# A change to a kernel

A Trainium2 kernel in raw Bass. Each change is traced through the code before it is run; then its result is given, and at the end why.

## The inputs

The reference program's inputs, by name, type and shape:

~~~text
x: float32 [2, 512, 144]
cond_1152: float32 [2, 144]
L0_cond_W_qkv: float32 [144, 432]
L0_cond_b_qkv: float32 [432]
L0_cond_W_proj: float32 [144, 144]
L0_cond_b_proj: float32 [144]
L0_cond_W_fc1: float32 [144, 576]
L0_cond_b_fc1: float32 [576]
L0_cond_W_fc2: float32 [576, 144]
L0_cond_b_fc2: float32 [144]
L0_cond_W_ada: float32 [144, 864]
L0_cond_b_ada: float32 [864]
L1_cond_qkv_w: float32 [144, 432]
L1_cond_qkv_b: float32 [432]
L1_cond_proj_w: float32 [144, 144]
L1_cond_proj_b: float32 [144]
L1_cond_fc1_w: float32 [144, 576]
L1_cond_fc1_b: float32 [576]
L1_cond_fc2_w: float32 [576, 144]
L1_cond_fc2_b: float32 [144]
L1_cond_ada_w: float32 [144, 864]
L1_cond_ada_b: float32 [864]
L2_cond_P: float32 [144, 64]
L2_cond_W: float32 [2016, 144]
L2_cond_b: float32 [2016]
L3_cond_w_adaln: float32 [144, 864]
L3_cond_b_adaln: float32 [864]
L3_cond_w_qkv: float32 [144, 432]
L3_cond_b_qkv: float32 [432]
L3_cond_w_proj: float32 [144, 144]
L3_cond_b_proj: float32 [144]
L3_cond_w_gate: float32 [144, 4]
L3_cond_w1: float32 [4, 144, 576]
L3_cond_b1: float32 [4, 576]
L3_cond_w2: float32 [4, 576, 144]
L3_cond_b2: float32 [4, 144]
~~~

## The kernel

This version passes the check below. Parts that the changes do not touch are left out, as marked.

~~~python
from contextlib import ExitStack
import concourse.bass as bass
from concourse import mybir
from concourse.alu_op_type import AluOpType as ALU
F32 = mybir.dt.float32
F32R = mybir.dt.float32r
ACT = mybir.ActivationFunctionType
AX = mybir.AxisListType
RED = bass.bass_isa.ReduceOp
B, L, C = 2, 512, 144
T = B * L // 128
H, D = 16, 9
FF = 4 * C
E = 4
NL = 3
TAIL = C - 128
ROT = 64
GR = 4
NG = H // GR
# ... lines 20 to 22 left out
COLS = [W1C + FF, W1C + FF, W1C + E * FF + E]
GC = W1C + E * FF
NSQ = 16
TAYLOR = 12
EXPM_BANK = 5
MASKS_ON_ACT = 3
SCORES_AFTER = 6
# ... lines 30 to 36 stand in the diff
def row_steps(n, m, at=ROW_AT):
    step, off = divmod(m - at, ROW_PERIOD)
    return [FIRST_ROWS + step] if n == 0 and off == 0 and 0 <= step < ROWS_IN_ATTENTION else []
def expm_steps(j):
    each = -(-(TAYLOR + NSQ) // (T + 1))
    return range(each * j, min(each * (j + 1), TAYLOR + NSQ))
def build(nc, t, out):
    with ExitStack() as ctx:
        def sb(name, shape, dt=F32):
            return ctx.enter_context(nc.sbuf_tensor(name, shape, dt))
        def sem(name):
            return ctx.enter_context(nc.semaphore(name))
        psum = ctx.enter_context(nc.psum_tensor("psum", [128, 8, 512], F32))
# ... lines 50 to 63 left out
        Vh = ws[:, 0:4096].rearrange("p (t h d) -> p t h d", t=T, h=H)
# ... lines 65 to 71 left out
        G = sb("G", [128, B, 5, 512])
        Gf = G[:].rearrange("p b m q -> p (b m q)")
        adaA = [Gf[:, 2368 * s:2368 * s + 1184] for s in range(2)]
        adaB = [Gf[0:17, 2368 * s + 1184:2368 * s + 2368] for s in range(2)]
        skA, skB = ws[:, 0:4096], ws[0:17, 4096:8192]
        hq = Gf[:, 0:T * 3 * C].rearrange("p (t c) -> p t c", t=T)
        prod = [ws[:, k * H * H * D:(k + 1) * H * H * D] for k in range(3)]
        hden = ws[:, 6912:6912 + T * H].rearrange("p (t h) -> p t h", t=T)
        hmax = ws[:, 7040:7040 + 2 * H].rearrange("p (t h) -> p t h", t=2)
# ... lines 81 to 93 left out
        srepB = sb("srepB", [17, B, 128])
# ... lines 95 to 101 left out
        sgn = sb("sgn", [ROT, ROT])
        thr = sb("thr", [128, NSQ])
        eye2 = sb("eye2", [128, 2 * ROT])
        skew = sb("skew", [128, ROT])
        skp = sb("skp", [128, 2, ROT])
        n1 = sb("n1", [128, 2])
        sq = sb("sq", [128, 3, NSQ])
        Rm = sb("Rm", [128, 2, ROT])
        Rk = sb("Rk", [128, 2, ROT])
        QA = sb("QA", [128, 2, C])
        vrow = sb("vrow", [128, C])
        vsq = sb("vsq", [128, C])
        qs = sb("qs", [128, 8])
# ... lines 115 to 122 left out
        hS = tBf.rearrange("p (n h k) -> p n h k", n=4, h=H)
# ... lines 124 to 132 left out
        den = sb("den", [128, T])
        filled = [sem(f"bank{k}_filled") for k in range(8)]
        drained = [sem(f"bank{k}_drained") for k in range(8)]
        const_in = sem("const_in")
        ada_in = [sem(f"ada{n}_in") for n in range(NL)]
# ... lines 138 to 162 left out
        dots_done = sem("dots_done")
        reflector_done = sem("reflector_done")
        basis_updated = sem("basis_updated")
        var_done = sem("var_done")
        rstd_done = sem("rstd_done")
        kept_done = sem("kept_done")
        ut_done = sem("ut_done")
# ... lines 170 to 175 stand in the diff
        head_norm = sem("head_norm")
        lg_ready = sem("lg_ready")
        stored = sem("stored")
        dve_step = sem("dve_step")
        pool_step = sem("pool_step")
        ada_h = [t[f"ada{n}"] for n in range(NL)]
        block = ctx.enter_context(nc.Block())
        use = {}
        uses = [0] * 8
        def full(eng, job):
            k, n = use[job]
            eng.wait_ge(filled[k], n)
            return psum[:, k, :]
# ... lines 189 to 197 left out
        @block.tensor
        def _(pe):
            def claim(job, k):
                if uses[k]:
                    pe.wait_ge(drained[k], uses[k])
                uses[k] += 1
                use[job] = (k, uses[k])
# ... lines 205 to 225 stand in the diff
                    claim("skew", 5)
                o = psum[:, 5, :]
                for j in range(ROT // 8 * part, ROT // 8 * (part + 1)):
                    pe.matmul(o[0:ROT, 2 * j:2 * j + 2], skA[:, j * ROT:(j + 1) * ROT], cA[:, 3, :], start=True, stop=False)
                    last = tail_mm(o[0:ROT, 2 * j:2 * j + 2], skB[:, j * ROT:(j + 1) * ROT], cB[:, 3, :])
                if part == 7:
                    last.then_inc(filled[5], 1)
            def exponential(k):
                if k == 0:
                    pe.wait_ge(rm_init, 1)
                o = claim(("expm", k), EXPM_BANK)
                if k:
                    evacuated(pe, ("expm", k - 1))
                for b in range(B):
                    rows = slice(64 * b, 64 * b + 64)
                    for s in range(2):
                        left = skp[rows, s, :] if k < TAYLOR else Rm[rows, 1 - s, :]
                        last = pe.matmul(o[rows, s * ROT:(s + 1) * ROT], left, Rm[rows, s, :], start=True, stop=True)
                last.then_inc(filled[EXPM_BANK], 1)
            def reflect_row(i):
                if i:
                    pe.wait_ge(basis_updated, i)
                o = claim(("house", i), 7)
                pe.matmul(o[:, 0:C - i], ident[0:ROT, i:i + 1].broadcast_to([ROT, 128]), QA[0:ROT, 0, i:C],
                          start=True, stop=True).then_inc(filled[7], 1)
            def subspace_map():
                pe.wait_ge(basis_updated, ROT)
                o = claim("UT", 6)
                pe.transpose(o[0:ROT, 0:64], QA[64:128, 0, 0:ROT], ident[64:128, 64:128])
                pe.transpose(o[0:ROT, 64:C], QA[0:80, 1, 0:ROT], ident[0:80, 0:80]).then_inc(filled[6], 1)
                pe.wait_ge(ut_done, 1)
                pe.wait_ge(rm_less_one, 1)
                o = claim("RU", 6)
                for b in range(B):
                    rows = slice(64 * b, 64 * b + 64)
                    last = pe.matmul(o[rows, 0:C], Rm[rows, 1, :], UTx[rows, 0:C], start=True, stop=True)
                last.then_inc(filled[6], 1)
                evacuated(pe, "RU")
                for b in range(B):
                    o = claim(("MA", b), 6)
                    rows = slice(64 * b, 64 * b + 64)
                    pe.matmul(o[:, 0:C], UTx[rows, 0:128], RU[rows, :], start=True, stop=True)
                    pe.matmul(o[0:96, C:2 * C], UTx[rows, 128:224], RU[rows, :], start=True, stop=True).then_inc(filled[6], 1)
            pe.wait_ge(const_in, 16 * 7)
            pe.wait_ge(silu_done, 1)
            def to_features(s):
                for half in range(2):
                    pe.wait_ge(xe_dup, 2 * (2 * s + half + 1))
                    o = claim(("tA", s, half), 2 * half)
                    for j in range(4):
                        last = pe.transpose(o[:, j * 128:(j + 1) * 128], xe[:, 4 * half + j, 0:128], ident[:])
                    last.then_inc(filled[2 * half], 1)
                    o = claim(("tB", s, half), 2 * half + 1)
                    for j in range(4):
                        last = pe.transpose(o[0:96, j * 128:(j + 1) * 128], xe[:, 4 * half + j, 128:224], ident[:])
                    last.then_inc(filled[2 * half + 1], 1)
            for i in range(FIRST_ROWS):
                if i == 0:
                    pe.wait_ge(basis_in, 16)
                    pe.wait_ge(const_in, 16 * 7)
# ... lines 286 to 302 stand in the diff
            def token_major(name, s, wa, wb, width, banks):
                for pair in range(T // 2):
                    if pair % 2 == 0:
                        ready(s, pair // 2)
                    k = banks[pair % len(banks)]
                    o = claim((*name, pair), k)
                    for j in range(2):
                        tok = slice((2 * pair + j) * 128, (2 * pair + j + 1) * 128)
                        pe.matmul(o[:, j * width:(j + 1) * width], tA[:, tok], wa(pair // 2), start=True, stop=False)
                        last = tail_mm(o[:, j * width:(j + 1) * width], tB[:, tok], wb(pair // 2))
                    last.then_inc(filled[k], 1)
            def st_mm(n, i, kb, half):
                if kb == 0 and half == 0:
                    evacuated(pe, ("mt", n, i))
                claim(("st", n, i, kb, half), 2 * half)
                for s in range(2):
                    last = pe.matmul(psum[:, 2 * half + s, :], km[:, i % 3, 2 * s + half, kb * 128:(kb + 1) * 128],
                                     q2[:, i % 2, :], start=True, stop=True)
                last.then_inc(filled[2 * half], 1)
            def pv_mm(n, i, kb):
                if kb == 0:
                    claim(("pv", n, i), 6)
# ... lines 325 to 327 left out
                for c in range(GR):
                    pr, s = c % 2, c // 2
                    last = pe.matmul(psum[32 * c:32 * c + 32, 6, :], Vh[:, (i // NG) * 4 + kb, (i % NG) * GR + c, :],
                                     Pb[:, (unit + pr) % 4, s, :], start=(kb == 0), stop=(kb == 3))
                if kb == 3:
                    last.then_inc(filled[6], 1)
            def mx_mm(n, i, qt, j):
                for c in ((0, 2, 1, 3)[j],):
                    k = 4 + j % 2
                    o = claim(("mx", n, i, qt, c), k)
                    pe.matmul(o, q1[:, i % 2, qt * 128:(qt + 1) * 128], km[:, i % 3, c, :],
                              start=True, stop=True).then_inc(filled[k], 1)
                    for step in row_steps(n, (i * 4 + qt) * 4 + j):
                        reflect_row(step)
            def mt_mm(n, i):
                pe.wait_ge(mt_done, 2 * (n // 2 * 8 + i + 1))
                o = claim(("mt", n, i), 7)
                for qt in range(4):
                    last = pe.transpose(o[:, qt * 128:(qt + 1) * 128], mt[:, i % 2, qt * 128:(qt + 1) * 128], ident[:])
                last.then_inc(filled[7], 1)
            def ot_mm(n, i):
                evacuated(pe, ("pv", n, i))
                o = claim(("ot", n, i), 7)
                for qt in range(4):
                    last = pe.transpose(o[:, qt * 128:(qt + 1) * 128], oT[:, i % 2, qt * 128:(qt + 1) * 128], ident[:])
                last.then_inc(filled[7], 1)
            def hidden(n, e, b, s):
                ready(s, b)
                for m, (c0, w) in enumerate(MC):
                    k = m % 4
                    o = claim(("f1", n, e, b, m), k)
                    c = W1C + e * FF + c0
                    pe.matmul(o[0:w, :], WAs[n][:, c:c + w], tA[:, b * L:(b + 1) * L], start=True, stop=False)
                    tail_mm(o[0:w, :], WBs[n][:, c:c + w], tB[:, b * L:(b + 1) * L]).then_inc(filled[k], 1)
            def back(n, e, b):
                for m in range(1, 5):
                    evacuated(pe, ("f1", n, e, b, m))
                for pair in range(2):
                    k = 4 + (2 * b + pair) % 4
                    o = claim(("f2", n, e, 2 * b + pair), k)
                    for j in range(2):
                        tok = slice((2 * pair + j) * 128, (2 * pair + j + 1) * 128)
                        for m, (c0, w) in enumerate(MC):
                            w += m == 4
                            last = pe.matmul(o[:, j * C:(j + 1) * C], G[0:w, b, m, tok], W2s[n][0:w, e, m, :],
                                             start=(m == 0), stop=(m == 4))
                    last.then_inc(filled[k], 1)
            def qk_mm(n, s, i, part):
                b, g = divmod(i, NG)
                o = claim(("qk", n, i, part), 7)
                c = (QC, KC)[part] + g * 128
                pe.matmul(o, WAs[n][:, c:c + 128], tA[:, b * L:(b + 1) * L], start=True, stop=False)
                tail_mm(o, WBs[n][:, c:c + 128], tB[:, b * L:(b + 1) * L]).then_inc(filled[7], 1)
            def attention_mm(n, s):
# ... lines 382 to 388 left out
                for u in range(UNITS + SCORES_AFTER + 2):
                    g, part = divmod(u, 4)
                    maxima, scores, values = unit_of(u), unit_of(u - SCORES_AFTER), unit_of(u - SCORES_AFTER - 1)
                    if maxima and part == 0:
# ... lines 393 to 395 left out
                    for half in range(2):
# ... lines 397 to 400 left out
                        if half == 0:
                            if values:
                                pv_mm(n, *values)
                            if part == 0 and 0 <= g - 3 < B * NG:
                                ot_mm(n, g - 3)
                        elif part == 0 and 0 <= g - 1 < B * NG:
                            mt_mm(n, g - 1)
                        elif part in (1, 2) and g + 1 < B * NG:
                            qk_mm(n, s, g + 1, part == 1)
# ... lines 410 to 412 left out
            for n in range(NL):
# ... lines 414 to 418 left out
                if n == 1:
                    for j in range(T):
                        b, v = divmod(j, 4)
                        if v == 0:
                            ready(s, b)
                        o = claim(("hqkv", j), j)
                        tok = slice(j * 128, (j + 1) * 128)
                        pe.matmul(o[:, 0:3 * C], tA[:, tok], WAs[n][:, 0:3 * C], start=True, stop=False)
# ... lines 427 to 436 stand in the diff
                to_features(s + 1)
                token_major(("proj", n), s + 1, lambda b, n=n: WAs[n][:, PC:PC + C], lambda b, n=n: WBs[n][:, PC:PC + C], C, [4, 5, 6, 7])
                to_features(s + 2)
                if n == NL - 1:
                    o = claim("logits", 7)
                    for tt in range(T):
                        ready(s + 2, tt // 4)
                        tok = slice(tt * 128, (tt + 1) * 128)
                        pe.matmul(o[:, tt * E:(tt + 1) * E], tA[:, tok], WAs[n][:, GC:GC + E], start=True, stop=False)
                        last = tail_mm(o[:, tt * E:(tt + 1) * E], tB[:, tok], WBs[n][:, GC:GC + E])
                    last.then_inc(filled[7], 1)
# ... lines 448 to 461 left out
        def _(sp):
# ... lines 463 to 466 left out
            def vectors(n):
                sp.dma_start(adaA[n % 2], ada_h[n][0:128, :]).then_inc(ada_in[n], 16)
                sp.dma_start(adaB[n % 2], ada_h[n][128:145, :]).then_inc(ada_in[n], 16)
# ... lines 470 to 486 left out
            for b in range(B):
                evacuated(sp, ("gate", 0, b))
# ... lines 489 to 502 left out
        def _(dve):
            steps = [0]
            def then(ins):
                steps[0] += 1
                ins.then_inc(dve_step, 1)
                dve.wait_ge(dve_step, steps[0])
# ... lines 509 to 520 left out
            dve.tensor_scalar(cA[:, 2, :], cA[:, 1, :], 1.0, None, ALU.add)
            then(dve.tensor_scalar(cB[:, 2, :], cB[:, 1, :], 1.0, None, ALU.add))
            dve.reciprocal(cA[:, 2, :], cA[:, 2, :])
            then(dve.reciprocal(cB[:, 2, :], cB[:, 2, :]))
            dve.tensor_tensor(cA[:, 3, :], cA[:, 0, :], cA[:, 2, :], ALU.mult)
            then(dve.tensor_tensor(cB[:, 2, :], cB[:, 0, :], cB[:, 2, :], ALU.mult))
            then(dve.tensor_scalar(cB[:, 3, :], cB[:, 2, :], silu_fix[:, 0:1], silu_fix[:, 1:2], ALU.mult, ALU.add))
            dve.tensor_copy(srepA[:], cA[:, 3, :].unsqueeze(2).broadcast_to([128, B, 128]))
            dve.tensor_copy(srepB[:], cB[:, 3, :].unsqueeze(2).broadcast_to([17, B, 128])).then_inc(silu_done, 1)
            def ada_vectors(n):
                v = full(dve, ("ada", n))[:, 0:16].rearrange("p (k a b) -> p k a b", k=4, a=2)
                for kind in range(4):
                    dve.tensor_scalar(mod[:, n, kind, 0, :], v[:, kind, 0, :], float(kind % 2), None, ALU.add)
                    ins = dve.tensor_scalar(mod[0:96, n, kind, 1, :], v[0:96, kind, 1, :], float(kind % 2), None, ALU.add)
                ins.then_inc(empty(("ada", n)), 1)
            def gate_vectors(n):
                for b in range(B):
                    o = full(dve, ("gate", n, b))
                    dve.tensor_copy(gates[:, n, b, :], o[:, 0:2 * C]).then_inc(empty(("gate", n, b)), 1)
            def generators():
                dve.wait_ge(sgn_in, 32)
                o = full(dve, "skew")
                for b in range(B):
                    ins = dve.tensor_tensor(skew[64 * b:64 * b + 64, :], o[0:ROT, b:2 * ROT:2], sgn[:], ALU.mult)
                ins.then_inc(empty("skew"), 1)
                evacuated(dve, "skew")
                dve.tensor_reduce(n1[:, 0:1], skew[:], AX.X, ALU.add, apply_absolute_value=True).then_inc(rowsum, 1)
            def exponential_start():
                dve.wait_ge(norm_max, 1)
                then(dve.tensor_tensor(sq[:, 0], n1[:, 1:2].broadcast_to([128, NSQ]), thr[:], ALU.is_gt))
                dve.tensor_scalar(sq[:, 1], sq[:, 0], -1.0, 1.0, ALU.mult, ALU.add)
                then(dve.tensor_scalar(sq[:, 2], sq[:, 0], -0.5, 1.0, ALU.mult, ALU.add))
                w = NSQ
                while w > 1:
                    w //= 2
                    then(dve.tensor_tensor(sq[:, 2, 0:w], sq[:, 2, 0:w], sq[:, 2, w:2 * w], ALU.mult))
                then(dve.tensor_scalar(skp[:, 1, :], skew[:], sq[:, 2, 0:1], None, ALU.mult))
                dve.tensor_scalar(skp[:, 0, :], skp[:, 1, :], -1.0, None, ALU.mult)
                dve.tensor_copy(Rm_flat, eye2[:]).then_inc(rm_init, 1)
            def exponential(k):
                job = ("expm", k)
                if k >= TAYLOR:
                    sk = k - TAYLOR
                    if k == TAYLOR:
                        evacuated(dve, ("expm", k - 1))
                    dve.tensor_scalar(Rk_flat, Rm_flat, sq[:, 1, sk:sk + 1], None, ALU.mult).then_inc(kept_done, 1)
                o = full(dve, job)[:, 0:2 * ROT]
                if k < TAYLOR:
                    dve.scalar_tensor_tensor(Rm_flat, o, 1.0 / (TAYLOR - k), eye2[:], ALU.mult, ALU.add).then_inc(empty(job), 1)
                else:
                    dve.wait_ge(kept_done, sk + 1)
                    dve.scalar_tensor_tensor(Rm_flat, o, sq[:, 0, sk:sk + 1], Rk_flat, ALU.mult, ALU.add).then_inc(empty(job), 1)
                if k >= TAYLOR:
                    evacuated(dve, job)
            def exponential_end():
                dve.tensor_tensor(Rm_flat, Rm_flat, eye2[:], ALU.subtract).then_inc(rm_less_one, 1)
            def reflect_dots(i):
                dve.wait_ge(vrow_ready, i + 1)
                if i:
                    dve.wait_ge(basis_updated, i)
                for c in range(2):
                    ins = dve.tensor_tensor_reduce(out=junk[:, c, i:C], in0=QA[:, c, i:C], in1=vrow[:, i:C], scale=1.0,
                                                   scalar=0.0, op0=ALU.mult, op1=ALU.add, accum_out=dots[:, c:c + 1])
                ins.then_inc(dots_done, 1)
# ... lines 585 to 590 stand in the diff
                for c in range(2):
                    ins = dve.scalar_tensor_tensor(QA[:, c, i:C], vrow[:, i:C], ucol[:, c:c + 1], QA[:, c, i:C], ALU.mult, ALU.add)
                ins.then_inc(basis_updated, 1)
            def subspace_map():
                o = full(dve, "UT")
                dve.tensor_copy(UTx[0:64, 0:C], o[0:ROT, 0:C])
                dve.tensor_copy(UTx[64:128, 0:C], o[0:ROT, 0:C]).then_inc(empty("UT"), 1)
# ... lines 598 to 603 left out
                for b in range(B):
# ... lines 605 to 610 left out
                    dve.tensor_tensor(MB[64:96, b, :], MBf[64:96, b, :], MB[64:96, b, :].bitcast(F32), ALU.subtract).then_inc(m_done, 1)
            norms = [0]
            def layernorm(s):
                for tt in range(T):
                    ins = dve.bn_stats(stats[:, tt, :], x[:, tt, :])
                then(ins)
                for tt in range(T):
                    ins = dve.bn_aggr(mv[:, tt, :], stats[:, tt, :])
                then(ins)
                dve.tensor_scalar(vare[:], mv[:, :, 1], EPS, None, ALU.add).then_inc(var_done, 1)
                norms[0] += 1
                dve.wait_ge(rstd_done, norms[0])
                for tt in range(T):
                    dve.tensor_scalar(xe[:, tt, 0:C], x[:, tt, :], mv[:, tt, 0:1], rstd[:, tt:tt + 1],
                                      ALU.subtract, ALU.mult).then_inc(xe_nat, 1)
            def mains(s, n, kind):
                for half in range(2):
# ... lines 628 to 630 left out
                    if kind is None:
                        ins = dve.tensor_copy(dst, o)
                    else:
                        ins = dve.tensor_scalar(dst, o, mod[:, n, kind + 1, 0, half:half + 1],
                                                mod[:, n, kind, 0, half:half + 1], ALU.mult, ALU.add)
                    ins.then_inc(empty(job), 1)
            def low_tail_weights(n):
                dve.wait_ge(raw_in[n], 16)
                dve.wait_ge(wb_high, n + 1)
                dve.tensor_tensor(WBs[n][64:96, 0:COLS[n]], raws[n][64:96, 0:COLS[n]],
                                  WBs[n][64:96, 0:COLS[n]].bitcast(F32), ALU.subtract).then_inc(wb_done, 1)
            for i in range(FIRST_ROWS):
# ... lines 643 to 663 stand in the diff
            dve.memset(G[64:65, :, 4, :], 1.0).then_inc(preset, 1)
            sent = [0]
            def gated(name, n, which):
                for pair in range(T // 2):
                    job = (*name, pair)
                    o = full(dve, job)
                    if sent[0] >= 4:
                        dve.wait_ge(x_done, sent[0] - 3)
                    gt = gates[:, n, pair // 2, which * C:(which + 1) * C].unsqueeze(1).broadcast_to([128, 2, C])
                    dve.tensor_tensor(tmp[:, sent[0] % 4, :].rearrange("p (j c) -> p j c", j=2),
                                      o[:, 0:2 * C].rearrange("p (j c) -> p j c", j=2), gt, ALU.mult).then_inc(empty(job), 1)
                    sent[0] += 1
            def normalised(n, i):
# ... lines 677 to 679 left out
                then(dve.reciprocal(rden[:], o[:, D::32]))
                heads = o.rearrange("p (q c d) -> p q c d", q=4, c=GR)
                dst = xe[:, 4 * b:4 * b + 4, g * GR * D:(g + 1) * GR * D].rearrange("p q (c d) -> p q c d", c=GR)
                rd = rden[:].rearrange("p (q c) -> p q c", q=4)
                for qt in range(4):
                    ins = dve.tensor_tensor(dst[:, qt], heads[:, qt, :, 0:D], rd[:, qt].unsqueeze(2).broadcast_to([128, GR, D]), ALU.mult)
                ins.then_inc(empty(job), 1)
            def split(n, i, part):
                job = ("qk", n, i, part)
                o = full(dve, job)
                unit = n // 2 * 8 + i
                dve.wait_ge(hi_done, 2 * unit + 2 - part)
                if part == 1 and unit:
                    dve.wait_ge(km_act, MASKS_ON_ACT * unit)
                    dve.wait_ge(km_pool, (GR - MASKS_ON_ACT) * unit)
                dve.scalar_tensor_tensor(k_tmp[:] if part else q1[:, i % 2, :], hi_tmp[:, part, :].bitcast(F32),
                                         neg_lo[:, part:part + 1], o, ALU.mult, ALU.add).then_inc(empty(job), 1)
            def attention(n):
                split(n, 0, 1)
                split(n, 0, 0)
                for u in range(UNITS + SCORES_AFTER + 2):
                    g, part = divmod(u, 4)
                    maxima = unit_of(u)
                    for j, c in enumerate((0, 2, 1, 3)):
                        if maxima:
                            job = ("mx", n, g, part, c)
                            o = full(dve, job)
                            dve.tensor_reduce(nmx[:, g % 2, part * 4 + c:part * 4 + c + 1], o, AX.X, ALU.max,
                                              negate=True).then_inc(empty(job), 1)
                            for step in row_steps(n, 4 * u + j, DOTS_AT):
                                reflect_dots(step)
                            for step in row_steps(n, 4 * u + j, UPDATE_AT):
                                reflect_update(step)
                        if j == 0 and part in (2, 3) and g + 1 < B * NG:
                            split(n, g + 1, part == 2)
                        if j == 1 and part == 0 and 0 <= g - 3 < B * NG:
                            normalised(n, g - 3)
                    if part == 0 and 0 <= g - 1 < B * NG:
                        job = ("mt", n, g - 1)
                        o = full(dve, job)
                        dve.tensor_tensor(q2[:, (g - 1) % 2, :], q1[:, (g - 1) % 2, :].bitcast(F32), o, ALU.add).then_inc(empty(job), 1)
                normalised(n, B * NG - 1)
# ... lines 722 to 760 stand in the diff
                for b in range(B):
                    dst = xe[:, 4 * b:4 * b + 4, 0:C]
                    for u in range(4):
                        for hh in range(4):
                            fr, to = slice(32 * u, 32 * u + 32), slice(32 * hh, 32 * hh + 32)
                            src = hO[fr, 4 * b:4 * b + 4, :].rearrange("p v (g h d) -> p h g v d", h=4, d=D)[:, hh]
                            rd = hden[fr, 4 * b:4 * b + 4, :].rearrange("p v (g h) -> p h g v", h=4)[:, hh]
                            d = dst[to, :, 4 * u * D:4 * (u + 1) * D].rearrange("p g (v d) -> p g v d", v=4)
                            ins = dve.tensor_tensor(d, src, rd.unsqueeze(3).broadcast_to([32, 4, 4, D]), ALU.mult)
# ... lines 770 to 773 left out
            for n in range(NL):
# ... lines 775 to 791 left out
                else:
# ... lines 793 to 795 left out
                    then(dve.tensor_reduce(m1[:], lg[:], AX.X, ALU.max))
                    other = lg[:].unsqueeze(2).broadcast_to([128, T, E, E])
                    own = lg[:].unsqueeze(3).broadcast_to([128, T, E, E])
                    dve.tensor_tensor(ahead, other, own, ALU.is_gt)
                    then(dve.tensor_tensor(tied, other, own, ALU.is_equal))
                    then(dve.tensor_tensor(tied, tied, tri[:].unsqueeze(1).broadcast_to([128, T, E, E]), ALU.mult))
                    then(dve.tensor_tensor(ahead, ahead, tied, ALU.add))
                    then(dve.tensor_reduce(cnt[:, 0], ahead, AX.X, ALU.add))
                    then(dve.tensor_scalar(cnt[:, 0], cnt[:, 0], 1.5, None, ALU.is_lt))
                    dve.tensor_tensor(cw[:], lg[:], m1[:].unsqueeze(2).broadcast_to([128, T, E]), ALU.subtract).then_inc(lg_ready, 1)
                    dve.wait_ge(lg_exp, 1)
                    then(dve.tensor_tensor(cw[:], cnt[:, 1], cnt[:, 0], ALU.mult))
                    then(dve.tensor_reduce(den[:], cw[:], AX.X, ALU.add))
                    then(dve.reciprocal(den[:], den[:]))
                    then(dve.tensor_tensor(cw[:], cw[:], den[:].unsqueeze(2).broadcast_to([128, T, E]), ALU.mult))
                    for e in range(E):
                        for pair in range(T // 2):
                            job = ("f2", n, e, pair)
                            o = full(dve, job)
                            for j in range(2):
                                tt = 2 * pair + j
                                if e == 0:
                                    ins = dve.tensor_scalar(acc[:, tt, :], o[:, j * C:(j + 1) * C], cw[:, tt, e:e + 1], None, ALU.mult)
                                else:
                                    ins = dve.scalar_tensor_tensor(acc[:, tt, :], o[:, j * C:(j + 1) * C], cw[:, tt, e:e + 1],
                                                                   acc[:, tt, :], ALU.mult, ALU.add)
                            ins.then_inc(empty(job), 1)
                            evacuated(dve, job)
                            if e == E - 1:
                                gt = gates[:, n, pair // 2, C:2 * C].unsqueeze(1).broadcast_to([128, 2, C])
                                xs, ac = x[:, 2 * pair:2 * pair + 2, :], acc[:, 2 * pair:2 * pair + 2, :]
                                then(dve.tensor_tensor(ac, ac, gt, ALU.mult))
                                dve.tensor_tensor(xs, xs, ac, ALU.add).then_inc(x_final, 1)
                if n == 1:
# ... lines 830 to 833 left out
                    for pair in range(T // 2):
# ... lines 835 to 837 left out
                        ins = dve.tensor_tensor(xs, xs, o[:, 0:2 * C], ALU.add).then_inc(empty(job), 1)
                    evacuated(dve, job)
        @block.scalar
        def _(act):
# ... lines 842 to 844 left out
            def reflect_row(i):
# ... lines 846 to 849 left out
                act.activation(vrow[:, i:C], o[:, 0:C - i], ACT.Copy).then_inc(vrow_ready, 1)
                act.activation(vsq[:, i:C], o[:, 0:C - i], ACT.Square, bias=tiny[:], accum_out=qs[:, 0:1]).then_inc(empty(job), 1)
            def tails(s, n, kind):
                for half in range(2):
                    job = ("tB", s, half)
                    o = full(act, job)
                    for dst, rows in ((tB, slice(0, 96)), (tBf, slice(32, 64))):
                        d, r = by_quarters(dst[rows, half * L:(half + 1) * L], s), in_order(o[rows, :], s)
                        if kind is None:
                            ins = act.activation(d, r, ACT.Copy)
                        else:
                            ins = act.activation(d, r, ACT.Identity, scale=mod[rows, n, kind + 1, 1, half:half + 1],
                                                 bias=mod[rows, n, kind, 1, half:half + 1])
                    ins.then_inc(empty(job), 1)
            def out_copy(n, i):
                job = ("pv", n, i)
                act.activation(oT[:, i % 2, :], full(act, job), ACT.Copy).then_inc(empty(job), 1)
            def high(n, i, part):
                job = ("qk", n, i, part)
                o = full(act, job)
                if i:
                    evacuated(act, ("qk", n, i - 1, part))
                act.activation(hi_tmp[:, part, :], o, ACT.Copy).then_inc(hi_done, 1)
# ... lines 873 to 876 left out
            def attention(n):
# ... lines 878 to 885 left out
                for u in range(UNITS + SCORES_AFTER + 2):
                    g, part = divmod(u, 4)
                    scores = unit_of(u - SCORES_AFTER)
                    for pr in range(2):
                        if scores:
# ... lines 891 to 893 left out
                            act.activation(Pb[:, buf], psum[:, 2 * pr:2 * pr + 2, :], ACT.Exp,
                                           scale=float(D) ** -0.5).then_inc(empty(job), 1)
# ... lines 896 to 898 left out
                        if pr == 0 and part == 2 and g + 1 < B * NG:
                            masks(n, g + 1)
                    if part == 2 and 0 <= (u - 10) // 4 < B * NG:
                        out_copy(n, (u - 10) // 4)
                    if part in (1, 2) and g + 1 < B * NG:
                        high(n, g + 1, part == 1)
            def heads():
# ... lines 906 to 908 left out
                reflect_row(HEADS_ROW)
                for j in range(T):
                    act.wait_ge(hs_done, j + 1)
                    act.activation(hS[:, j % 4], hS[:, j % 4], ACT.Exp, scale=float(D) ** -0.5).then_inc(hp_done, 1)
                    for i in (HEADS_ROW + 2 * j + 1, HEADS_ROW + 2 * j + 2):
                        if i < ROT:
# ... lines 915 to 919 left out
            for i in range(FIRST_ROWS):
                reflect_row(i)
                if i == 3:
                    evacuated(act, ("ada", 0))
# ... lines 924 to 927 left out
            for n in range(NL):
                s = [0, 3, 7][n]
                if n:
                    evacuated(act, ("ada", n))
# ... lines 932 to 953 left out
        def _(pool):
            raised = {}
            def signal(ins, s):
                raised[s.name] = raised.get(s.name, 0) + 1
                ins.then_inc(s, 1)
                pool.wait_ge(s, raised[s.name])
            halves = [0]
            def tail_copies(half, job=None):
# ... lines 962 to 969 left out
                for k in range(1, 3):
                    at = 128 + 32 * k
                    signal(pool.tensor_copy(rows[:, :, at:at + TAIL], rows[:, :, 128:C]), xe_dup)
            def tail_lows(s):
                for half in range(2):
                    evacuated(pool, ("tB", s, half))
                    cols = slice(half * L, (half + 1) * L)
                    signal(pool.tensor_tensor(tB[32:64, cols], tBf[32:64, cols], tB[32:64, cols].bitcast(F32),
                                       ALU.subtract), tB_done)
            def add_to_x(name):
                for pair in range(T // 2):
                    evacuated(pool, (*name, pair))
                    xs = x[:, 2 * pair:2 * pair + 2, :].rearrange("p t c -> p (t c)")
                    signal(pool.tensor_tensor(xs, xs, tmp[:, pair % 4, :], ALU.add), x_done)
            def max_rows(n, i):
# ... lines 985 to 987 left out
                signal(pool.tensor_copy(mhi[:, i % 2, :], m), pool_step)
                signal(pool.tensor_copy(mt[:, i % 2, 27::32], mhi[:, i % 2, :].bitcast(F32)), mt_done)
                signal(pool.tensor_tensor(mt[:, i % 2, 28::32], m, mhi[:, i % 2, :].bitcast(F32), ALU.subtract), mt_done)
            norms = [0]
            def rstds():
                norms[0] += 1
                pool.wait_ge(var_done, norms[0])
                signal(pool.tensor_tensor(rstd[:], vare[:], power[:, 0:T], ALU.pow), rstd_done)
            def masks(n, i):
# ... lines 997 to 1000 left out
                for c in range(MASKS_ON_ACT, GR):
                    signal(pool.tensor_scalar(km[:, i % 3, c, :], k_tmp[:], neg_lo[:, 2 + c:3 + c], None, ALU.mult), km_pool)
            def attention(n):
                masks(n, 0)
                for u in range(UNITS + 1):
                    g, part = divmod(u, 4)
                    if part == 0 and g:
                        max_rows(n, g - 1)
                    if part == 2 and g + 1 < B * NG:
                        masks(n, g + 1)
                    for m in range(4):
                        for step in row_steps(n, 4 * u + m, DOTS_AT):
                            reflector(step)
                    if u == 28:
                        tail_copies(0, ("ot", n, 3))
                tail_copies(1, ("ot", n, 7))
            def heads():
                def products(j, half):
# ... lines 1019 to 1025 stand in the diff
                    signal(pool.tensor_tensor(pj, q[:, hh].unsqueeze(2).broadcast_to([128, H // 2, H, D]),
                                              k.unsqueeze(1).broadcast_to([128, H // 2, H, D]), ALU.mult), hprod_done)
                for j in range(2):
                    products(j, 0)
                    products(j, 1)
                for j in range(T):
                    reflector(HEADS_ROW + 2 * j)
                    if j + 2 < T:
                        products(j + 2, 0)
                    reflector(HEADS_ROW + 2 * j + 1)
                    if j + 2 < T:
                        products(j + 2, 1)
# ... lines 1038 to 1044 stand in the diff
                    pool.wait_ge(basis_updated, i)
# ... lines 1046 to 1055 stand in the diff
                    rstds()
                    for half in range(2):
                        tail_copies(half)
                if i == 4:
                    tail_lows(0)
                if i == 12:
                    pool.wait_ge(rowsum, 1)
                    signal(pool.partition_all_reduce(n1[:, 1:2], n1[:, 0:1], 128, RED.max), norm_max)
# ... lines 1064 to 1086 left out
def constants():
# ... lines 1088 to 1091 left out
    neg_lo[:, 0] = np.where((r >= D) & (r < 2 * D), -1, 0)
    neg_lo[:, 1] = np.where((r >= 2 * D) & (r < 3 * D), -1, 0)
# ... lines 1094 to 1098 left out
    tri = np.broadcast_to(np.tril(np.ones((E, E), np.float32), -1), (128, E, E))
    thr = np.broadcast_to(2.0 ** np.arange(NSQ, dtype=np.float32), (128, NSQ))
    sgn = np.triu(np.ones((ROT, ROT), np.float32), 1) - np.tril(np.ones((ROT, ROT), np.float32), -1)
    eye2 = np.tile(np.eye(ROT, dtype=np.float32), (2, 2))
    return {"ident": ident, "neg_lo": neg_lo, "silu_fix": silu_fix, "tri": tri, "thr": thr, "sgn": sgn, "eye2": eye2}
def lay_out(v):
# ... lines 1105 to 1124 left out
    def qkv(w):
        q, k, vv = (w[:, j * C:(j + 1) * C].reshape(-1, H, D) for j in range(3))
        oq = np.zeros((w.shape[0], H, 32), np.float32)
        ok = np.zeros((w.shape[0], H, 32), np.float32)
        for j in range(3):
            oq[:, :, j * D:(j + 1) * D] = q
            ok[:, :, j * D:(j + 1) * D] = k
        ok[C, :, 27:29] = 1
        ov = np.zeros((w.shape[0], H, D + 1), np.float32)
        ov[:, :, :D] = vv
        ov[C, :, D] = 1
# ... lines 1136 to 1149 left out
    for n, ((wq, bq, wp, bp, wa, ba), (w1, b1, w2, b2)) in enumerate(zip(names, ffs)):
# ... lines 1151 to 1165 left out
        a[f"ada{n}"] = np.concatenate([cols_tail3(six[k]) for k in (0, 1, 3, 4)] + [six[2], six[5]], 1)
    iu, ju = np.triu_indices(ROT, 1)
    sk = np.zeros((145, ROT, ROT), np.float32)
# ... lines 1169 to 1173 left out
    aug[:ROT] = f["L2_cond_P"].T
    aug[ROT:ROT + C] = np.eye(C, dtype=np.float32)
    a["aug"] = aug.reshape(2, 128, C).transpose(1, 0, 2)
    return {k: np.ascontiguousarray(z) for k, z in a.items()}
def kernel(**inputs):
# ... lines 1179 to 1182 left out
    t = {k: nc.dram_tensor(f"in_{k}", z.shape, F32, kind="ExternalInput").ap() for k, z in arrays.items()}
    out = nc.dram_tensor("x_out", (B * L, C), F32, kind="ExternalOutput").ap()
# ... lines 1185 to 1187 left out
~~~

## The check

Each version is built for the chip and then run in the instruction-level simulator with its race detector on. The run must end, and the outputs must be finite and agree with the reference within bounds. A version can fail by a data race, a semaphore race, a deadlock, NaN or inf, wrong values, a read of memory that it has not written, or a refusal by the build. The simulator fills memory that was never written with NaN and refuses most reads of bytes that still belong to an earlier tile.

## Change 1, to the kernel above

~~~diff
--- before.py
+++ after.py
@@ -30,7 +30,7 @@
 UNITS = 4 * B * NG
 def unit_of(v):
     return divmod(v, 4) if 0 <= v < UNITS else None
-ROW_PERIOD, ROW_AT, DOTS_AT, UPDATE_AT = 4, 2, 3, 5
+ROW_PERIOD, ROW_AT, DOTS_AT, UPDATE_AT = 6, 2, 3, 7
 ROWS_IN_ATTENTION = (8 * 16 - UPDATE_AT - 1) // ROW_PERIOD + 1
 FIRST_ROWS = ROT - ROWS_IN_ATTENTION - 2 * T
 HEADS_ROW = ROT - 2 * T
@@ -170,6 +170,7 @@
         m_done = sem("m_done")
         lg_exp = sem("lg_exp")
         hprod_done = sem("hprod_done")
+        hsum_done = sem("hsum_done")
         hs_done = sem("hs_done")
         hp_done = sem("hp_done")
         ho_done = sem("ho_done")
@@ -205,21 +206,25 @@
                 return psum[:, k, :]
             def tail_mm(o, lhsT, rhs, stop=True):
                 return pe.matmul(o, lhsT, rhs, start=False, stop=stop)
-            def ada_vectors(n):
-                pe.wait_ge(ada_in[n], 32)
-                o = claim(("ada", n), 6)
-                for kind in range(4):
+            def ada_vectors(n, part):
+                if part == 0:
+                    pe.wait_ge(ada_in[n], 32)
+                    claim(("ada", n), 6)
+                o = psum[:, 6, :]
+                for kind in (2 * part, 2 * part + 1):
                     for ab, (c0, m) in enumerate(((0, 128), (128, 96))):
                         at = (kind * 2 + ab) * B
                         c = kind * 224 + c0
                         pe.matmul(o[0:m, at:at + B], adaA[n % 2][:, c:c + m], cA[:, 3, :], start=True, stop=False)
                         last = tail_mm(o[0:m, at:at + B], adaB[n % 2][:, c:c + m], cB[:, 3, :])
-                last.then_inc(filled[6], 1)
+                if part == 1:
+                    last.then_inc(filled[6], 1)
             def gate_vectors(n):
                 for b in range(B):
-                    o = claim(("gate", n, b), 6)
+                    k = 6 - 2 * b
+                    o = claim(("gate", n, b), k)
                     pe.matmul(o[:, 0:2 * C], srepA[:, b, :], adaA[n % 2][:, 896:1184], start=True, stop=False)
-                    tail_mm(o[:, 0:2 * C], srepB[:, b, :], adaB[n % 2][:, 896:1184]).then_inc(filled[6], 1)
+                    tail_mm(o[:, 0:2 * C], srepB[:, b, :], adaB[n % 2][:, 896:1184]).then_inc(filled[k], 1)
             def generators(part):
                 if part == 0:
                     pe.wait_ge(skew_in, 32)
@@ -286,17 +291,19 @@
                 reflect_row(i)
                 if i == 0:
                     pe.wait_ge(silu_done, 1)
-                    ada_vectors(0)
-                if i == 1:
+                if i < 2:
+                    ada_vectors(0, i)
+                if i == 2:
                     gate_vectors(0)
                 if i == 3:
                     to_features(0)
                 if 4 <= i < 12:
                     generators(i - 4)
-                if i in (12, 14):
-                    ada_vectors(i // 2 - 5)
-                if i in (13, 15):
-                    gate_vectors(i // 2 - 5)
+                for n in (1, 2):
+                    if i in (9 + 3 * n, 10 + 3 * n):
+                        ada_vectors(n, i - 9 - 3 * n)
+                    if i == 11 + 3 * n:
+                        gate_vectors(n)
             def ready(s, half):
                 evacuated(pe, ("tA", s, half))
                 pe.wait_ge(tB_done, 2 * s + half + 1)
@@ -427,10 +434,13 @@
                         tail_mm(o[:, 0:3 * C], tB[:, tok], WBs[n][:, 0:3 * C]).then_inc(filled[j], 1)
                     reflect_row(HEADS_ROW)
                     for j in range(T + 1):
-                        for i in (HEADS_ROW + 2 * j + 1, HEADS_ROW + 2 * j + 2):
-                            if i < ROT:
+                        for part in range(3):
+                            for k in expm_steps(j)[part:part + 1]:
+                                exponential(k)
+                            i = HEADS_ROW + 2 * j + 1 + part
+                            if part < 2 and i < ROT:
                                 reflect_row(i)
-                        for k in expm_steps(j):
+                        for k in expm_steps(j)[3:]:
                             exponential(k)
                 else:
                     attention_mm(n, s)
@@ -585,6 +595,9 @@
             def reflect_update(i):
                 dve.wait_ge(reflector_done, i + 1)
                 beta, den = qs[:, 3:4], qs[:, 4:5]
+                alpha = vrow[:, i:i + 1]
+                then(dve.tensor_scalar(den, alpha, beta, qs[:, 0:1], ALU.mult, ALU.subtract))
+                dve.tensor_scalar(alpha, alpha, beta, None, ALU.subtract)
                 dve.reciprocal(den, den)
                 then(dve.scalar_tensor_tensor(ucol[:], QA[:, :, i], beta, dots[:], ALU.mult, ALU.subtract))
                 then(dve.tensor_scalar(ucol[:], ucol[:], den, -1.0, ALU.mult, ALU.mult))
@@ -643,21 +656,22 @@
                 if i == 0:
                     dve.wait_ge(basis_in, 16)
                 reflect_dots(i)
-                if i == 1:
+                if i == 2:
                     ada_vectors(0)
-                    gate_vectors(0)
-                if i == 2:
                     dve.wait_ge(x_in, 16)
                     layernorm(0)
+                if i == 3:
+                    gate_vectors(0)
                 if i == 4:
                     mains(0, 0, 0)
                 if i == 6:
                     low_tail_weights(0)
                 if i == 12:
                     generators()
-                if i in (13, 15):
-                    ada_vectors((i - 11) // 2)
-                    gate_vectors((i - 11) // 2)
+                for n in (1, 2):
+                    if i == 11 + 3 * n:
+                        ada_vectors(n)
+                        gate_vectors(n)
                 if i == 14:
                     dve.memset(ws[:, 0:4096], 0.0).then_inc(preset, 1)
                 reflect_update(i)
@@ -722,39 +736,46 @@
                 dve.wait_ge(empty(("ot", n, B * NG - 1)), use[("ot", n, B * NG - 1)][1])
             def heads():
                 exponential_start()
+                def exponentials(j, part):
+                    for k in expm_steps(j)[part:part + 1]:
+                        exponential(k)
                 for j in range(T + 1):
                     first, second = HEADS_ROW + 2 * j, HEADS_ROW + 2 * j + 1
                     if j < T:
                         reflect_dots(first)
-                    if j < T:
                         S = hS[:, j % 4]
                         dve.wait_ge(hprod_done, 2 * (j + 1))
                         if j >= 4:
                             dve.wait_ge(ho_done, j - 3)
-                        then(dve.tensor_reduce(S, prod[j % 2].rearrange("p (h k d) -> p h k d", h=H, k=H), AX.X, ALU.add))
+                        dve.tensor_reduce(S, prod[j % 2].rearrange("p (h k d) -> p h k d", h=H, k=H), AX.X, ALU.add).then_inc(hsum_done, 1)
+                    exponentials(j, 0)
+                    if j < T:
+                        reflect_update(first)
+                        dve.wait_ge(hsum_done, j + 1)
                         then(dve.tensor_reduce(hmax[:, j % 2], S, AX.X, ALU.max))
                         dve.tensor_tensor(S, S, hmax[:, j % 2].unsqueeze(2).broadcast_to([128, H, H]), ALU.subtract).then_inc(hs_done, 1)
-                        reflect_update(first)
-                    if j == 0:
+                    t1 = j - 1
+                    S1 = hS[:, t1 % 4]
+                    if j >= 1:
+                        dve.wait_ge(hp_done, t1 + 1)
+                        dve.tensor_reduce(hden[:, t1], S1, AX.X, ALU.add)
+                    if j < T:
                         reflect_dots(second)
                     if j >= 1:
-                        t1 = j - 1
-                        S = hS[:, t1 % 4]
-                        dve.wait_ge(hp_done, t1 + 1)
-                        dve.tensor_reduce(hden[:, t1], S, AX.X, ALU.add)
                         pv = prod[2].rearrange("p (h d k) -> p h d k", h=H, d=D)
                         vv = hq[:, t1, 2 * C:3 * C].rearrange("p (k d) -> p d k", k=H)
                         if t1:
                             dve.wait_ge(ho_done, t1)
-                        then(dve.tensor_tensor(pv, S.unsqueeze(2).broadcast_to([128, H, D, H]),
+                        then(dve.tensor_tensor(pv, S1.unsqueeze(2).broadcast_to([128, H, D, H]),
                                                vv.unsqueeze(1).broadcast_to([128, H, D, H]), ALU.mult))
-                        if j < T:
-                            reflect_dots(second)
+                    exponentials(j, 1)
+                    if j < T:
+                        reflect_update(second)
+                    if j >= 1:
                         dve.reciprocal(hden[:, t1], hden[:, t1])
                         dve.tensor_reduce(hO[:, t1, :].rearrange("p (h d) -> p h d", h=H), pv, AX.X, ALU.add).then_inc(ho_done, 1)
-                    if j < T:
-                        reflect_update(second)
-                    for k in expm_steps(j):
+                    exponentials(j, 2)
+                    for k in expm_steps(j)[3:]:
                         exponential(k)
                 exponential_end()
                 dve.wait_ge(ho_done, T)
@@ -1019,7 +1040,7 @@
                     if half == 0:
                         evacuated(pool, ("hqkv", j))
                         if j >= 2:
-                            pool.wait_ge(hs_done, j - 1)
+                            pool.wait_ge(hsum_done, j - 1)
                     hh = slice(half * H // 2, (half + 1) * H // 2)
                     q, k = (hq[:, j, p * C:(p + 1) * C].rearrange("p (h d) -> p h d", h=H) for p in range(2))
                     pj = prod[j % 2].rearrange("p (h k d) -> p h k d", h=H, k=H)[:, hh]
@@ -1038,7 +1059,7 @@
                 for half in range(2):
                     tail_copies(half, "heads")
             def reflector(i):
-                sigma, root, sign2, beta, den = (qs[:, c:c + 1] for c in range(5))
+                sigma, root, sign2, beta = (qs[:, c:c + 1] for c in range(4))
                 alpha = vrow[:, i:i + 1]
                 pool.wait_ge(vrow_ready, i + 1)
                 if i:
@@ -1046,10 +1067,7 @@
                 signal(pool.tensor_scalar(sign2, alpha, 0.0, -2.0, ALU.is_ge, ALU.mult), pool_step)
                 evacuated(pool, ("house", i))
                 signal(pool.tensor_tensor(root, sigma, power[:, T:T + 1], ALU.pow), pool_step)
-                signal(pool.tensor_scalar(beta, sign2, 1.0, root, ALU.add, ALU.mult), pool_step)
-                signal(pool.tensor_scalar(den, alpha, beta, sigma, ALU.mult, ALU.subtract), pool_step)
-                pool.wait_ge(dots_done, i + 1)
-                signal(pool.tensor_scalar(alpha, alpha, beta, None, ALU.subtract), reflector_done)
+                signal(pool.tensor_scalar(beta, sign2, 1.0, root, ALU.add, ALU.mult), reflector_done)
             for i in range(FIRST_ROWS):
                 reflector(i)
                 if i == 2:
~~~

### Trace

1. Hunks in order.
- `ROW_PERIOD` 4→6 and `UPDATE_AT` 5→7 move the rows run inside attention.
- `hsum_done` is a new semaphore.
- PE `ada_vectors` is split in two parts on bank 6. `gate_vectors` uses bank `6 - 2 * b`.
- The PE first-row schedule shifts, and PE heads interleaves `exponential` with `reflect_row`.
- DVE `reflect_update` takes over `den` and the `alpha` subtraction.
- The DVE first-row schedule shifts, and DVE heads is reordered.
- Pool `products` waits on `hsum_done`.
- Pool `reflector` loses `den`, `alpha` and the wait on `dots_done`.

2. Row counts. `ROWS_IN_ATTENTION` = (128-7-1)//6+1 = 21, `FIRST_ROWS` = 64-21-16 = 27, `HEADS_ROW` = 48. Attention covers rows 27 to 47. The last step is 20: row at m=122, dots at 123, update at 127, which is the last legal m. Before it, the next row at m=8 follows the update at m=7. No row is lost or doubled on PE, DVE and Pool, whose loops visit every m.

3. Does ACT visit the new row slots? They fall at m=2, 8, 14, 20, so m mod 4 alternates 2, 0, where it used to be 2 only. The ACT lines that place `reflect_row` in attention (896 to 898) are left out. This stays open; nothing printed shows a restriction to one residue.

4. Bank 7 in attention, for the new residue 0. At m=8 (u=2) PE issues mx(8), then claims bank 7 after the qk part-1 job issued at u=1. DVE drains that at u=2, j=0 through `split(n, g + 1, part == 2)`, right after mx(8), which PE has already issued. Its `hi_done` comes from ACT `high` at the end of u=1. No cycle.
A middle trip, m=80 (u=20, part 0): qk of u=18 was drained at u=19, so the house row goes out and `ot_mm` then claims bank 7. Its pv was copied by ACT at u=18. DVE takes dots at m=81, j=1, ahead of `normalised`, and needs only ACT and the house row. That holds too.

5. Could DVE block at an update while Pool sits in `masks`? Dots and updates fall on odd m. At part 2, `masks(n, g + 1)` needs the part-1 split, done by DVE at j=0, before any odd slot. `max_rows(n, g - 1)` needs only the previous unit's maxima. Pool therefore reaches `reflector`, and that order closes the question.

6. Reflector race: `dots_done` is no longer waited on in the printed code. Who orders `dots` before `ucol`? Both are on DVE, and the VectorE page of the Trainium skill says its drain does not make a same-engine read-after-write safe. In `reflect_update`, `then(dve.tensor_scalar(den, ...))` is issued after both dots instructions and waits for its own completion. ScalarE/VectorE queues are strict FIFO per the PSUM page, so the dots are complete by then. The `ucol` read comes after that wait.

7. Is `vrow` safe? Pool reads `alpha` for `sign2` and signals `reflector_done` only after `beta`; DVE waits `reflector_done` ≥ i+1 before it writes `alpha`. The dots' reads of `vrow` finished before the `den` step's wait. The written `alpha` and the reciprocal of `den` are followed by `then(... ucol ...)` and a second `then`. Only after these does the QA update read `vrow`, and `den` is read after the first of the two. All are ordered.

8. `qs[:, 0:1]` is a newly DVE-read operand. ACT writes it through `accum_out`, and Pool waits `evacuated(pool, ("house", i))` before `root`, so `reflector_done` carries that order to DVE. The next ACT write comes from row i+1, whose matmul waits `basis_updated` i+1, after the DVE reads. The operands are [128,1] fp32 pointer scalars of one dtype, so they are legal. The formula alpha*beta-sigma is unchanged.

9. First rows. PE i=0: row 0 and ada part 0; i=1: row 1 and part 1, which raises `filled[6]` once; i=2: row 2, gate b=0 claims bank 6 after ada drains, b=1 takes bank 4, its first use. DVE i=2: dots(2), ada, layernorm, then update(2). Pool `reflector(2)` no longer waits on dots and then runs `rstds()`, which layernorm needs. PE row 3 waits `basis_updated` 3, reached after those. DVE reads both gates at i=3, whose matmuls were issued at PE i=2. ACT's wait on ("ada", 0) at i=3 is met by DVE at i=2.
For n=1: PE 12, 13, then gates at 14; DVE ada and gates at 14 before update(14), with PE row 14 ahead of its gates. For n=2: 15, 16, 17, with 27 rows available. Bank 4 is claimed again through `drained[4]`. The reload of `adaA[0]` waits for both gate evacuations. The G memset stands after the loop, past gates(2). Closed by these positions.

10. Partial ada across row 1: each `start=True` matmul is followed at once by its tail into the same columns, and the intervening row writes bank 7. The bit clearing described by the Trainium skill's PSUM page harms no open sum.

11. Heads, j=0. `expm_steps` gives 4 steps per j up to j=6 and none for j=7, 8. PE: row 48, exp 0, row 49, exp 1, row 50, exp 2, exp 3. DVE: dots 48, reduce, exp 0, update 48, softmax, dots 49, exp 1, update 49, exp 2, exp 3. PE row 49 needs update 48, which comes after exp 0 on both engines; row 50 needs update 49, after exp 1 on both. Middle, j=3: steps 12 to 15; k=12 begins with `evacuated(dve, ("expm", k - 1))`, and later squarings end with their own evacuation, so Rm is settled. Last, j=8: `second` is skipped, t1=7, and `hp_done` ≥ 8 is met by ACT's last loop trip.

12. `hsum_done`: the reduce for j raises it to j+1. DVE waits that before the max, and Pool `products(j)` for j≥2 waits j-1, meaning the reduce of j-2 on the same `prod[j % 2]` is complete. Pool needs no softmax result. S slot reuse at j=4 waits `ho_done` 1, covering pv of token tile 0. ACT rows 49+2j follow exp j, which needs `hs_done`, raised before DVE's dots of `second`. Pool's `reflector(49+2j)` follows `products(j + 2, 0)`, whose wait is already met. No circle.

13. `hden`: reduced, then the pv `then` intervenes before the reciprocal; hO reads pv after the same wait. At j=0, S1 = hS[:, 3] is only named. The final hden reciprocal comes before the hO reduce that raises `ho_done`, which is waited ≥ T.

14. Weighing: no fault follows from the printed lines. The riskiest new access is the DVE read of `dots` and write of `alpha` without `dots_done`, closed by `then(dve.tensor_scalar(den, alpha, beta, qs[:, 0:1], ...))` after `dve.wait_ge(reflector_done, i + 1)`. The residual doubt is the unseen ACT row placement for the new residue. The forecast is a pass.

Verdict before the run: it passes the check (chance of passing: 84 in 100).

### Result

The version passed the check.

## Why change 1 passed

A near version deadlocked:

~~~text
DeadlockException: Deadlock detected!
simulate(): machine quiescent with 13 timeline(s) still parked — deadlock:
  Core 0: ACT waits for PE, PE waits for ACT.
  Core 0: ACT is stuck at I-5779 (EventSemaphore, just before kernel.py:870): bank7_filled (Sem107) is 3 and must be >= 4. PE I-89 (Matmult, kernel.py:253) would add 1, but comes 3 instructions after I-85, where PE is stuck; 138 more instructions would add to it.
  Core 0: PE is stuck at I-85 (Matmult, kernel.py:225): bank6_drained (Sem114) is 1 and must be >= 2. ACT I-5849 (Activation, kernel.py:901) would add 1, but comes 51 instructions after I-5779, where ACT is stuck; 37 more instructions would add to it.
[cut]
~~~

From that version to this one:

~~~diff
--- before.py
+++ after.py
@@ -31,5 +31,5 @@
 def unit_of(v):
     return divmod(v, 4) if 0 <= v < UNITS else None
-ROW_PERIOD, ROW_AT, DOTS_AT, UPDATE_AT = 4, 2, 3, 5
+ROW_PERIOD, ROW_AT, DOTS_AT, UPDATE_AT = 6, 2, 3, 7
 ROWS_IN_ATTENTION = (8 * 16 - UPDATE_AT - 1) // ROW_PERIOD + 1
 FIRST_ROWS = ROT - ROWS_IN_ATTENTION - 2 * T
@@ -222,7 +222,8 @@
             def gate_vectors(n):
                 for b in range(B):
-                    o = claim(("gate", n, b), 6)
+                    k = 6 - 2 * b
+                    o = claim(("gate", n, b), k)
                     pe.matmul(o[:, 0:2 * C], srepA[:, b, :], adaA[n % 2][:, 896:1184], start=True, stop=False)
-                    tail_mm(o[:, 0:2 * C], srepB[:, b, :], adaB[n % 2][:, 896:1184]).then_inc(filled[6], 1)
+                    tail_mm(o[:, 0:2 * C], srepB[:, b, :], adaB[n % 2][:, 896:1184]).then_inc(filled[k], 1)
             def generators(part):
                 if part == 0:
~~~

The weak place is the first-row schedule. PE issues `gate_vectors(0)` after row 2 and before row 3. DVE now drains both gates at `if i == 3:`, after `reflect_dots(3)`, which waits for `vrow_ready` 4. ACT can raise that only once PE has issued row 3.

In the near version both gates used bank 6, where ada is use 1 and gate b=0 is use 2. Gate b=1 therefore waited for `bank6_drained` 2. The message shows PE stuck there, with ACT stuck on `bank7_filled` 4, which is row 3. It names ACT I-5849 as one incrementer, with 37 more. The DVE link, the gate b=0 drain behind `reflect_dots(3)`, is read from the code and is likely.

`k = 6 - 2 * b` gives b=1 bank 4, unused until then, so `if uses[k]:` adds no wait. Row 3 goes out and DVE reaches the drain. For layers 1 and 2, PE and DVE handle gates at the same row (14 and 17), with the row ahead of the gates.

The new period matters separately. With 4 and 5, `FIRST_ROWS` is 64-31-16 = 17, so `i == 17` would never come for layer 2. With 6 and 7 it is 27. That fault alone was not run. The deciding rule, that a bank is claimed only after its last use is drained, comes from the code.

On a chip. No chip run of this version is shown, and a pass in the simulator leaves that open.

The trace in hindsight. Step 9 decided it: "b=1 takes bank 4, its first use", with the gates read by DVE at i=3 and "27 rows available". It gave the facts that break the circle but never said that bank 6 would close one through row 3, and step 14 ranked the `dots` and `alpha` accesses as riskiest instead. Step 3 rested on left-out ACT lines; the pass settles, for the simulator, that ACT serves rows at both residues.

To carry over. When a consumer's drain is moved to a later row of an interleaved schedule, check whether the producer claims the same PSUM bank again before issuing what that row needs, and whether the loop still reaches every new row index.
